# Rebalancing the first layer's normalisation between VectorE and GPSIMD for some batch pairs, with per-pair semaphore counts and a later final statistics chain

A Trainium2 kernel in raw Bass, reviewed for correctness before it was run.

## The reference

~~~python
import numpy as np
import jax
import jax.numpy as jnp
def _softmax(x, axis=-1):
    return jax.nn.softmax(x, axis=axis)
def _gelu(x):
    return jax.nn.gelu(x, approximate=True)
def _silu(x):
    return jax.nn.silu(x)
def _sigmoid(x):
    return jax.nn.sigmoid(x)
def _layernorm(x, axis=-1, eps=1e-05):
    m = jnp.mean(x, axis=axis, keepdims=True)
    v = jnp.var(x, axis=axis, keepdims=True)
    return (x - m) / jnp.sqrt(v + eps)
def _scatter_add(tgt, idx, src, axis=0):
    return tgt.at[idx].add(src)
def _segment_sum(src, seg, n):
    return jax.ops.segment_sum(src, seg, n)
kernel_name = 'mk_cond_seq_d1_seqx_r4_0da689'
def setup_inputs(seed: int=0):
    np.random.seed(seed)
    _w = jnp.asarray
    def _rec_inputs():
        import jax
        import jax.numpy as jnp
        _rk = jax.random.key(seed)
        x = -0.000125 + 0.9999 * jax.random.normal(jax.random.fold_in(_rk, 1), (16, 256, 256), jnp.float32)
        _lenS = 256 - jax.random.randint(jax.random.fold_in(_rk, 7), (16,), 0, max(1, 256 // 4) + 1, jnp.int32)
        _lenS2 = 256 - jax.random.randint(jax.random.fold_in(_rk, 8), (16,), 0, max(1, 256 // 4) + 1, jnp.int32)
        condB_t = jax.random.uniform(jax.random.fold_in(_rk, 11), (16,), jnp.float32, 0.0, 0.983423)
        return (x, condB_t)
    x, condB_t = _rec_inputs()
    def _L0_cond_setup():
        import jax, jax.numpy as jnp
        import numpy as np
        import math
        B, S, D, E = (32, 256, 256, 128)
        def _layer_norm(x, gamma, beta, eps=1e-05):
            mean = jnp.mean(x, axis=(-2, -1), keepdims=True)
            var = jnp.mean(jnp.square(x - mean), axis=(-2, -1), keepdims=True)
            return (x - mean) * jax.lax.rsqrt(var + eps) * gamma + beta
        def _noise_encoding(t, channels):
            half = channels // 2
            freqs = jnp.exp(jnp.arange(half, dtype=jnp.float32) * (-math.log(10000.0) / (half - 1)))
            emb = 5000.0 * t[:, None] * freqs[None, :]
            return jnp.concatenate([jnp.sin(emb), jnp.cos(emb)], axis=1)
        key = jax.random.key(seed)
        ks = jax.random.split(key, 20)
        def lin(k, fan_in, shape):
            return jax.random.normal(k, shape, jnp.float32) / np.sqrt(fan_in)
        inp = {'x': jax.random.normal(ks[0], (B, S, D), jnp.float32), 't': jax.random.uniform(ks[1], (B,), jnp.float32), 'W1': lin(ks[2], E, (E, 4 * E)), 'b1': jnp.zeros((4 * E,), jnp.float32), 'W2': lin(ks[3], 4 * E, (4 * E, 4 * E)), 'b2': jnp.zeros((4 * E,), jnp.float32), 'Wsc': lin(ks[4], 4 * E, (4 * E, D)), 'bsc': jnp.zeros((D,), jnp.float32), 'Wsh': lin(ks[5], 4 * E, (4 * E, D)), 'bsh': jnp.zeros((D,), jnp.float32), 'gamma': jnp.ones((S, D), jnp.float32), 'beta': jnp.zeros((S, D), jnp.float32), 'W_in': lin(ks[6], D, (D, D)), 'b_in': jnp.zeros((D,), jnp.float32), 'W_out': lin(ks[7], D, (D, D)), 'b_out': jnp.zeros((D,), jnp.float32)}
        return inp
    _L0_cond_all = _L0_cond_setup()
    _L0_cond_in = {k: v for k, v in _L0_cond_all.items() if k in ('W1', 'b1', 'W2', 'b2', 'Wsc', 'bsc', 'Wsh', 'bsh', 'gamma', 'beta', 'W_in', 'b_in', 'W_out', 'b_out')}
    del _L0_cond_all
    return {'x': x, 'condB_t': condB_t, 'L0_cond_W1': _L0_cond_in['W1'], 'L0_cond_b1': _L0_cond_in['b1'], 'L0_cond_W2': _L0_cond_in['W2'], 'L0_cond_b2': _L0_cond_in['b2'], 'L0_cond_Wsc': _L0_cond_in['Wsc'], 'L0_cond_bsc': _L0_cond_in['bsc'], 'L0_cond_Wsh': _L0_cond_in['Wsh'], 'L0_cond_bsh': _L0_cond_in['bsh'], 'L0_cond_gamma': _L0_cond_in['gamma'], 'L0_cond_beta': _L0_cond_in['beta'], 'L0_cond_W_in': _L0_cond_in['W_in'], 'L0_cond_b_in': _L0_cond_in['b_in'], 'L0_cond_W_out': _L0_cond_in['W_out'], 'L0_cond_b_out': _L0_cond_in['b_out']}
def reference(x, condB_t, L0_cond_W1, L0_cond_b1, L0_cond_W2, L0_cond_b2, L0_cond_Wsc, L0_cond_bsc, L0_cond_Wsh, L0_cond_bsh, L0_cond_gamma, L0_cond_beta, L0_cond_W_in, L0_cond_b_in, L0_cond_W_out, L0_cond_b_out):
    import jax
    import jax.numpy as jnp
    def _L0_cond_ref(x, t, W1, b1, W2, b2, Wsc, bsc, Wsh, bsh, gamma, beta, W_in, b_in, W_out, b_out):
        import jax, jax.numpy as jnp
        import numpy as np
        import math
        B, S, D, E = (32, 256, 256, 128)
        def _layer_norm(x, gamma, beta, eps=1e-05):
            mean = jnp.mean(x, axis=(-2, -1), keepdims=True)
            var = jnp.mean(jnp.square(x - mean), axis=(-2, -1), keepdims=True)
            return (x - mean) * jax.lax.rsqrt(var + eps) * gamma + beta
        def _noise_encoding(t, channels):
            half = channels // 2
            freqs = jnp.exp(jnp.arange(half, dtype=jnp.float32) * (-math.log(10000.0) / (half - 1)))
            emb = 5000.0 * t[:, None] * freqs[None, :]
            return jnp.concatenate([jnp.sin(emb), jnp.cos(emb)], axis=1)
        h = _noise_encoding(t, E)
        h = jax.nn.silu(h @ W1 + b1)
        h = h @ W2 + b2
        scale = (h @ Wsc + bsc)[:, None, :]
        shift = (h @ Wsh + bsh)[:, None, :]
        out = jax.nn.silu(scale * _layer_norm(x, gamma, beta) + shift)
        out = out @ W_in + b_in
        out = jax.nn.silu(scale * _layer_norm(out, gamma, beta) + shift)
        out = out @ W_out + b_out
        return out + x
    x = _L0_cond_ref(x, condB_t, L0_cond_W1, L0_cond_b1, L0_cond_W2, L0_cond_b2, L0_cond_Wsc, L0_cond_bsc, L0_cond_Wsh, L0_cond_bsh, L0_cond_gamma, L0_cond_beta, L0_cond_W_in, L0_cond_b_in, L0_cond_W_out, L0_cond_b_out)
    return x
_drawn_inputs = setup_inputs
def setup_inputs(seed=0):
    import zlib
    import numpy as np
    out = dict(_drawn_inputs(seed))
    spreads = {'L0_cond_b1': (0.0, 0.1),
     'L0_cond_b2': (0.0, 0.1),
     'L0_cond_bsc': (0.0, 0.1),
     'L0_cond_bsh': (0.0, 0.1),
     'L0_cond_gamma': (1.0, 0.2),
     'L0_cond_beta': (0.0, 0.281),
     'L0_cond_b_in': (0.0, 0.1),
     'L0_cond_b_out': (0.0, 0.1)}
    factors = {}
    for name, (base, spread) in spreads.items():
        noise = np.random.default_rng([zlib.crc32(name.encode()), seed]).standard_normal(out[name].shape)
        drawn = base * np.exp(spread * noise) if base else spread * noise
        out[name] = jnp.asarray(drawn.astype(out[name].dtype))
    for name, factor in factors.items():
        out[name] = (out[name] * factor).astype(out[name].dtype)
    return out
~~~

## The kernel before

This version passed the check below.

~~~python
from contextlib import ExitStack
import math
import numpy as np
import concourse.bass as bass
from concourse import mybir
F32 = mybir.dt.float32
BF16 = mybir.dt.bfloat16
ALU = mybir.AluOpType
ACT = mybir.ActivationFunctionType
AX = mybir.AxisListType
P = 128
B, S, D = 16, 256, 256
E = 128
H = 4 * E
C = D // P
KH = H // P
BP = 2
NP = B // BP
EPS = 1e-5
assert C == 2
GROUPS = ((0, 1), (1, 2), (2, 3), (3, 5), (5, 7), (7, NP))
CHAIN_OF_STEP = {0: 2, 1: 3, 3: 4, 4: 5}
N_WARM = 12
PRODUCTS = ["Y0", "Y1"] + [f"{layer}{p + 2 if layer == 'Y' else p}" for p in range(NP - 2) for layer in "YO"] + [f"O{NP - 2}", f"O{NP - 1}"]
ACCUMULATORS = 3
WARM_AFTER = 4
WARM_BETWEEN = 2
TURN_1 = 6.25
TURN_2 = 17.0 / 512.0
TURN_3 = 2.0 * math.pi - TURN_1 - TURN_2
ROUND = 1.5 * 2.0 ** 23
PI_BELOW = 3.1415925
COL_B1, COL_B2, COL_BSC, COL_BSH, COL_BIN, COL_BOUT = 0, KH, 2 * KH, 2 * KH + C, 2 * KH + 2 * C, 2 * KH + 3 * C
N_BIAS = 2 * KH + 4 * C
COL_FREQ, COL_TURNS, COL_PHASE = 0, 1, 2
def build(nc, x, t, w1, w2, wsc, wsh, biases, gamma, beta, w_in, w_out, enc, out):
    with ExitStack() as ctx:
        def sb(name, shape, dt=F32):
            return ctx.enter_context(nc.sbuf_tensor(name, shape, dt))
        def sem(name):
            return ctx.enter_context(nc.semaphore(name))
        x_sb = sb("x_sb", [P, NP, C, BP, S])
        act1 = sb("act1", [P, NP, C, BP, S])
        act2 = sb("act2", [P, NP, C, BP, S])
        o_sb = sb("o_sb", [P, NP, C, BP, S])
        squares = sb("squares", [P, S], BF16)
        w1_sb = sb("w1_sb", [P, H])
        w2_sb = sb("w2_sb", [P, KH, H])
        wss_sb = sb("wss_sb", [P, KH, 2, D])
        win_sb = sb("win_sb", [P, C, D])
        wout_sb = sb("wout_sb", [P, C, D])
        gamma_sb = sb("gamma_sb", [P, C, S])
        beta_sb = sb("beta_sb", [P, C, S])
        bias_sb = sb("bias_sb", [P, N_BIAS])
        enc_sb = sb("enc_sb", [P, 3])
        t_sb = sb("t_sb", [P, B])
        mean_w = sb("mean_w", [P, P])
        wsum = sb("wsum", [P, C])
        wmean = sb("wmean", [P, C])
        minus_half = sb("minus_half", [P, B])
        zeros = sb("zeros", [P, 512], BF16)
        angle = sb("angle", [P, B])
        turns = sb("turns", [P, B])
        h0 = sb("h0", [P, B])
        h1 = sb("h1", [P, KH, B])
        h2 = sb("h2", [P, KH, B])
        cond = sb("cond", [P, 2, C, B])
        mean_b = sb("mean_b", [P, 1])
        b_in_c = sb("b_in_c", [P, C])
        bn = sb("bn", [P, B, 6])
        part = sb("part", [P, B, 2])
        dev = sb("dev", [P, B])
        dev2 = sb("dev2", [P, B])
        neg_m1 = sb("neg_m1", [P, B])
        var1 = sb("var1", [P, B])
        rstd1 = sb("rstd1", [P, B])
        rowsum = sb("rowsum", [P, NP, C, BP])
        shift2 = sb("shift2", [P, NP, C, BP])
        wrow = sb("wrow", [P, NP, C, BP])
        wrow_sum = sb("wrow_sum", [P, NP, BP])
        sumsq = sb("sumsq", [P, NP, C, BP])
        sumsq_sum = sb("sumsq_sum", [P, NP, BP])
        var2 = sb("var2", [P, NP, BP])
        rstd2 = sb("rstd2", [P, NP, BP])
        big = [ctx.enter_context(nc.psum_tensor(f"big{i}", [P, C, BP * S], F32)) for i in range(ACCUMULATORS)]
        stat1 = ctx.enter_context(nc.psum_tensor("stat1", [P, 512], F32))
        stat2 = ctx.enter_context(nc.psum_tensor("stat2", [P, 512], F32))
        t_in, enc_in, w1_in, bias_in, w2_in = sem("t_in"), sem("enc_in"), sem("w1_in"), sem("bias_in"), sem("w2_in")
        wsc_in, wsh_in, win_in, wout_in = sem("wsc_in"), sem("wsh_in"), sem("win_in"), sem("wout_in")
        gamma_in, beta_in = sem("gamma_in"), sem("beta_in")
        x_in = [sem(f"x_in{p}") for p in range(NP)]
        out_done = sem("out_done")
        enc_step = sem("enc_step")
        zeros_set, consts_set = sem("zeros_set"), sem("consts_set")
        h0_ready, h1_mm, h1_ready = sem("h0_ready"), sem("h1_mm"), sem("h1_ready")
        h2_mm, h2_ready, cond_mm, cond_ready = sem("h2_mm"), sem("h2_ready"), sem("cond_mm"), sem("cond_ready")
        wsum_ready, wmean_ready = sem("wsum_ready"), sem("wmean_ready")
        mean_b_mm, mean_b_ready, b_in_c_ready = sem("mean_b_mm"), sem("mean_b_ready"), sem("b_in_c_ready")
        bn_done, part_ready = sem("bn_done"), sem("part_ready")
        mean1_mm, dev_ready, dev2_ready = sem("mean1_mm"), sem("dev_ready"), sem("dev2_ready")
        negm1_ready, var1_mm, var1_ready = sem("negm1_ready"), sem("var1_mm"), sem("var1_ready")
        rstd1_ready, centred, scaled, z1_ready = sem("rstd1_ready"), sem("centred"), sem("scaled"), sem("z1_ready")
        scaled_first, z1_first_ready = sem("scaled_first"), sem("z1_first_ready")
        act1_ready, mean2_mm, y_mm = sem("act1_ready"), sem("mean2_mm"), sem("y_mm")
        wrow_ready, wrow_sum_ready, sumsq_sum_ready = sem("wrow_ready"), sem("wrow_sum_ready"), sem("sumsq_sum_ready")
        shift2_ready, squared, var2_mm, var2_ready = sem("shift2_ready"), sem("squared"), sem("var2_mm"), sem("var2_ready")
        rstd2_ready, weighted, z2_ready, act2_ready = sem("rstd2_ready"), sem("weighted"), sem("z2_ready"), sem("act2_ready")
        o_mm, o_ready = sem("o_mm"), sem("o_ready")
        def bias_col(col, k=0):
            return bias_sb[:, col + k:col + k + 1]
        def y_slot(p):
            return big[PRODUCTS.index(f"Y{p}") % ACCUMULATORS]
        def o_slot(p):
            return big[PRODUCTS.index(f"O{p}") % ACCUMULATORS]
        def wait_accumulator(pe, name):
            n = PRODUCTS.index(name)
            if n >= ACCUMULATORS:
                last = PRODUCTS[n - ACCUMULATORS]
                q = int(last[1:])
                if last[0] == "Y":
                    pe.wait_ge(weighted, C * BP * (q + 1))
                else:
                    pe.wait_ge(o_ready, C * (q + 1))
        block = ctx.enter_context(nc.Block())
        @block.sync
        def _(sp):
            def load_x(p):
                sp.dma_start(x_sb[:, p], x[p]).then_inc(x_in[p], 16)
            sp.dma_start(t_sb[:], t.rearrange("(a b) -> a b", a=1).to_broadcast([P, B])).then_inc(t_in, 16)
            sp.dma_start(enc_sb[:], enc).then_inc(enc_in, 16)
            sp.dma_start(bias_sb[:], biases).then_inc(bias_in, 16)
            sp.dma_start(w1_sb[:], w1).then_inc(w1_in, 16)
            sp.dma_start(w2_sb[:], w2.rearrange("(k p) n -> p k n", p=P)).then_inc(w2_in, 16)
            load_x(0)
            sp.dma_start(wss_sb[:, :, 0, :], wsc.rearrange("(k p) n -> p k n", p=P)).then_inc(wsc_in, 16)
            sp.dma_start(wss_sb[:, :, 1, :], wsh.rearrange("(k p) n -> p k n", p=P)).then_inc(wsh_in, 16)
            load_x(1)
            sp.dma_start(gamma_sb[:], gamma).then_inc(gamma_in, 16)
            sp.dma_start(beta_sb[:], beta).then_inc(beta_in, 16)
            sp.dma_start(win_sb[:], w_in.rearrange("(k p) n -> p k n", p=P)).then_inc(win_in, 16)
            load_x(2)
            load_x(3)
            sp.dma_start(wout_sb[:], w_out.rearrange("(k p) n -> p k n", p=P)).then_inc(wout_in, 16)
            for p in range(4, NP):
                load_x(p)
            for p in range(NP):
                for c in range(C):
                    sp.wait_ge(o_ready, C * p + c + 1)
                    sp.dma_start(out[p, :, c], o_sb[:, p, c]).then_inc(out_done, 16)
            sp.wait_ge(out_done, 16 * C * NP)
        @block.gpsimd
        def _(pool):
            nc.gpsimd.memset(minus_half[:], -0.5)
            nc.gpsimd.memset(mean_w[:], 1.0 / P).then_inc(consts_set, 1)
            pool.wait_ge(consts_set, 1)
            def layer1_rstd(g):
                lo, hi = BP * GROUPS[g][0], BP * GROUPS[g][1]
                pool.wait_ge(var1_ready, g + 1)
                nc.gpsimd.tensor_tensor(rstd1[:, lo:hi], var1[:, lo:hi], minus_half[:, lo:hi], ALU.pow).then_inc(rstd1_ready, 1)
            def layer1_input(p):
                if p == 0:
                    pool.wait_ge(gamma_in, 16)
                    pool.wait_ge(beta_in, 16)
                pool.wait_ge(centred, p + 1)
                nc.gpsimd.tensor_tensor(act1[:, p, :, 1], act1[:, p, :, 1], gamma_sb[:], ALU.mult).then_inc(scaled, 1)
                pool.wait_ge(scaled, p + 1)
                nc.gpsimd.tensor_tensor(act1[:, p, :, 1], act1[:, p, :, 1], beta_sb[:], ALU.add).then_inc(z1_ready, 1)
            def layer2_rstd(p):
                pool.wait_ge(var2_ready, p + 1)
                nc.gpsimd.tensor_tensor(rstd2[:, p], var2[:, p], minus_half[:, 0:BP], ALU.pow).then_inc(rstd2_ready, 1)
            for p in range(3):
                layer1_rstd(p)
                layer1_input(p)
            layer1_rstd(3)
            for p in range(NP):
                if CHAIN_OF_STEP.get(p + 1, 0) > 3:
                    layer1_rstd(CHAIN_OF_STEP[p + 1])
                layer2_rstd(p)
                if p + 3 < NP:
                    layer1_input(p + 3)
        @block.scalar
        def _(act):
            nc.scalar.preload_act_table_set("silu_and_others")
            act.wait_ge(enc_step, 8)
            nc.scalar.activation(h0[:], angle[:], ACT.Sin).then_inc(h0_ready, 1)
            act.wait_ge(h1_mm, 1)
            act.wait_ge(bias_in, 16)
            for k in range(KH):
                nc.scalar.activation(h1[:, k], big[0][:, 0, k * B:(k + 1) * B], ACT.Silu,
                                     bias=bias_col(COL_B1, k)).then_inc(h1_ready, 1)
            def modulated_silu(buf, p, b, c, **kw):
                i = BP * p + b
                return nc.scalar.activation(buf[:, c, b], buf[:, c, b], ACT.Silu, bias=cond[:, 1, c, i:i + 1],
                                            scale=cond[:, 0, c, i:i + 1], **kw)
            def activate1(p):
                act.wait_ge(z1_ready, p + 1)
                act.wait_ge(z1_first_ready, p + 1)
                for c in range(C):
                    for b in range(BP):
                        modulated_silu(act1[:, p], p, b, c,
                                       accum_out=rowsum[:, p, c, b:b + 1]).then_inc(act1_ready, 1)
            def square2(p):
                act.wait_ge(shift2_ready, p + 1)
                for c in range(C):
                    act.wait_ge(y_mm, C * p + c + 1)
                    for b in range(BP):
                        if C * BP * p + BP * c + b:
                            act.wait_ge(squared, C * BP * p + BP * c + b)
                        nc.scalar.activation(squares[:], y_slot(p)[:, c, b * S:(b + 1) * S], ACT.Square,
                                             bias=shift2[:, p, c, b:b + 1],
                                             accum_out=sumsq[:, p, c, b:b + 1]).then_inc(squared, 1)
            def activate2(p):
                for b in range(BP):
                    act.wait_ge(z2_ready, BP * p + b + 1)
                    for c in range(C):
                        modulated_silu(act2[:, p], p, b, c).then_inc(act2_ready, 1)
            act.wait_ge(cond_ready, 1)
            activate1(0)
            activate1(1)
            for p in range(NP):
                square2(p)
                if p > 0:
                    activate2(p - 1)
                if p + 2 < NP:
                    activate1(p + 2)
            activate2(NP - 1)
        @block.vector
        def _(dve):
            nc.vector.memset(zeros[:], 0.0).then_inc(zeros_set, 1)
            dve.wait_ge(t_in, 16)
            dve.wait_ge(enc_in, 16)
            nc.vector.tensor_scalar(angle[:], t_sb[:], 5000.0, enc_sb[:, COL_FREQ:COL_FREQ + 1],
                                    ALU.mult, ALU.mult).then_inc(enc_step, 1)
            dve.wait_ge(enc_step, 1)
            nc.vector.tensor_scalar(turns[:], angle[:], 1.0 / (2.0 * math.pi), enc_sb[:, COL_TURNS:COL_TURNS + 1],
                                    ALU.mult, ALU.add).then_inc(enc_step, 1)
            dve.wait_ge(enc_step, 2)
            nc.vector.tensor_scalar(turns[:], turns[:], ROUND, -ROUND, ALU.add, ALU.add).then_inc(enc_step, 1)
            for n, part_of_turn in enumerate((TURN_1, TURN_2, TURN_3)):
                dve.wait_ge(enc_step, 3 + n)
                nc.vector.scalar_tensor_tensor(angle[:], turns[:], -part_of_turn, angle[:],
                                               ALU.mult, ALU.add).then_inc(enc_step, 1)
            dve.wait_ge(enc_step, 6)
            nc.vector.tensor_scalar(angle[:], angle[:], enc_sb[:, COL_PHASE:COL_PHASE + 1], PI_BELOW,
                                    ALU.add, ALU.min).then_inc(enc_step, 1)
            dve.wait_ge(enc_step, 7)
            nc.vector.tensor_scalar(angle[:], angle[:], -PI_BELOW, None, ALU.max).then_inc(enc_step, 1)
            def stats1(p):
                dve.wait_ge(x_in[p], 16)
                for b in range(BP * p, BP * (p + 1)):
                    nc.vector.bn_stats(bn[:, b], x_sb[:, p, :, b % BP]).then_inc(bn_done, 1)
                for b in range(BP * p, BP * (p + 1)):
                    dve.wait_ge(bn_done, b + 1)
                    nc.vector.bn_aggr(part[:, b], bn[:, b]).then_inc(part_ready, 1)
            def stats1_deviation(g):
                lo, hi = BP * GROUPS[g][0], BP * GROUPS[g][1]
                dve.wait_ge(mean1_mm, g + 1)
                nc.vector.tensor_tensor(dev[:, lo:hi], part[:, lo:hi, 0], stat1[:, lo:hi], ALU.subtract).then_inc(dev_ready, 1)
                nc.vector.tensor_scalar(neg_m1[:, lo:hi], stat1[:, lo:hi], -1.0, None, ALU.mult).then_inc(negm1_ready, 1)
                dve.wait_ge(dev_ready, g + 1)
                nc.vector.tensor_tensor(dev2[:, lo:hi], dev[:, lo:hi], dev[:, lo:hi], ALU.mult).then_inc(dev2_ready, 1)
            def stats1_variance(g):
                lo, hi = BP * GROUPS[g][0], BP * GROUPS[g][1]
                dve.wait_ge(var1_mm, g + 1)
                nc.vector.tensor_scalar(var1[:, lo:hi], stat1[:, lo:hi], EPS, None, ALU.add).then_inc(var1_ready, 1)
            def group_of(p):
                return next(n for n, (lo, hi) in enumerate(GROUPS) if lo <= p < hi)
            def centre1(p):
                dve.wait_ge(rstd1_ready, group_of(p) + 1)
                dve.wait_ge(negm1_ready, group_of(p) + 1)
                i = BP * p + 1
                nc.vector.tensor_scalar(act1[:, p, :, 1], x_sb[:, p, :, 1], neg_m1[:, i:i + 1], rstd1[:, i:i + 1],
                                        ALU.add, ALU.mult).then_inc(centred, 1)
            def weigh_first(p):
                if p == 0:
                    dve.wait_ge(gamma_in, 16)
                    dve.wait_ge(beta_in, 16)
                dve.wait_ge(negm1_ready, group_of(p) + 1)
                nc.vector.scalar_tensor_tensor(act1[:, p, :, 0], x_sb[:, p, :, 0], neg_m1[:, BP * p:BP * p + 1], gamma_sb[:],
                                               ALU.add, ALU.mult).then_inc(scaled_first, 1)
                dve.wait_ge(rstd1_ready, group_of(p) + 1)
                dve.wait_ge(scaled_first, p + 1)
                nc.vector.scalar_tensor_tensor(act1[:, p, :, 0], act1[:, p, :, 0], rstd1[:, BP * p:BP * p + 1], beta_sb[:],
                                               ALU.mult, ALU.add).then_inc(z1_first_ready, 1)
            def mean2_partial(p):
                dve.wait_ge(act1_ready, C * BP * (p + 1))
                nc.vector.tensor_tensor(wrow[:, p], rowsum[:, p], wmean[:].unsqueeze(2).to_broadcast([P, C, BP]),
                                        ALU.mult).then_inc(wrow_ready, 1)
                dve.wait_ge(wrow_ready, p + 1)
                nc.vector.tensor_tensor(wrow_sum[:, p], wrow[:, p, 0], wrow[:, p, 1], ALU.add).then_inc(wrow_sum_ready, 1)
            def mean_shift2(p):
                dve.wait_ge(mean2_mm, p + 1)
                nc.vector.tensor_tensor(shift2[:, p], b_in_c[:].unsqueeze(2).to_broadcast([P, C, BP]),
                                        stat2[:, 0:BP].unsqueeze(1).to_broadcast([P, C, BP]),
                                        ALU.subtract).then_inc(shift2_ready, 1)
            def variance2(p):
                dve.wait_ge(var2_mm, p + 1)
                nc.vector.tensor_scalar(var2[:, p], stat2[:, 0:BP], float(P) / (S * D), EPS,
                                        ALU.mult, ALU.add).then_inc(var2_ready, 1)
            def sum_squares2(p):
                dve.wait_ge(squared, C * BP * (p + 1))
                nc.vector.tensor_tensor(sumsq_sum[:, p], sumsq[:, p, 0], sumsq[:, p, 1], ALU.add).then_inc(sumsq_sum_ready, 1)
            def weight2(p):
                for c in range(C):
                    for b in range(BP):
                        nc.vector.scalar_tensor_tensor(act2[:, p, c, b], y_slot(p)[:, c, b * S:(b + 1) * S],
                                                       shift2[:, p, c, b:b + 1], gamma_sb[:, c],
                                                       ALU.add, ALU.mult).then_inc(weighted, 1)
            def normalise2(p):
                dve.wait_ge(rstd2_ready, p + 1)
                dve.wait_ge(weighted, C * BP * (p + 1))
                for b in range(BP):
                    nc.vector.scalar_tensor_tensor(act2[:, p, :, b], act2[:, p, :, b], rstd2[:, p, b:b + 1],
                                                   beta_sb[:], ALU.mult, ALU.add).then_inc(z2_ready, 1)
            def finish(p):
                for c in range(C):
                    dve.wait_ge(o_mm, C * p + c + 1)
                    nc.vector.scalar_tensor_tensor(o_sb[:, p, c].rearrange("q b s -> q (b s)"), o_slot(p)[:, c],
                                                   bias_col(COL_BOUT, c),
                                                   x_sb[:, p, c].rearrange("q b s -> q (b s)"),
                                                   ALU.add, ALU.add).then_inc(o_ready, 1)
            stats1(0)
            stats1_deviation(0)
            stats1_variance(0)
            dve.wait_ge(bias_in, 16)
            dve.wait_ge(h2_mm, 1)
            nc.vector.tensor_tensor(h2[:], big[1][:, 0, 0:KH * B].rearrange("p (k b) -> p k b", k=KH),
                                    bias_sb[:, COL_B2:COL_B2 + KH].unsqueeze(2).to_broadcast([P, KH, B]),
                                    ALU.add).then_inc(h2_ready, 1)
            centre1(0)
            stats1(1)
            weigh_first(0)
            stats1_deviation(1)
            dve.wait_ge(mean_b_mm, 1)
            nc.vector.tensor_scalar(mean_b[:], stat2[:, 0:1], 1.0 / C, None, ALU.mult).then_inc(mean_b_ready, 1)
            dve.wait_ge(win_in, 16)
            nc.vector.tensor_reduce(wsum[:], win_sb[:], AX.X, ALU.add).then_inc(wsum_ready, 1)
            dve.wait_ge(mean_b_ready, 1)
            nc.vector.tensor_scalar(b_in_c[:], bias_sb[:, COL_BIN:COL_BIN + C], mean_b[:, 0:1], None,
                                    ALU.subtract).then_inc(b_in_c_ready, 1)
            dve.wait_ge(wsum_ready, 1)
            nc.vector.tensor_scalar(wmean[:], wsum[:], float(P) / (S * D), None, ALU.mult).then_inc(wmean_ready, 1)
            stats1(2)
            stats1_variance(1)
            dve.wait_ge(cond_mm, 1)
            nc.vector.tensor_tensor(cond[:].rearrange("p a c b -> p (a c) b"),
                                    big[2][:, 0, 0:2 * C * B].rearrange("p (k b) -> p k b", k=2 * C),
                                    bias_sb[:, COL_BSC:COL_BSC + 2 * C].unsqueeze(2).to_broadcast([P, 2 * C, B]),
                                    ALU.add).then_inc(cond_ready, 1)
            stats1_deviation(2)
            centre1(1)
            weigh_first(1)
            dve.wait_ge(wmean_ready, 1)
            dve.wait_ge(b_in_c_ready, 1)
            mean2_partial(0)
            stats1(3)
            stats1_variance(2)
            mean_shift2(0)
            stats1(4)
            centre1(2)
            mean2_partial(1)
            weigh_first(2)
            mean_shift2(1)
            stats1_deviation(3)
            sum_squares2(0)
            stats1(5)
            weight2(0)
            stats1_variance(3)
            variance2(0)
            mean2_partial(2)
            centre1(3)
            normalise2(0)
            mean_shift2(2)
            sum_squares2(1)
            weigh_first(3)
            weight2(1)
            centre1(4)
            variance2(1)
            mean2_partial(3)
            stats1(6)
            normalise2(1)
            mean_shift2(3)
            stats1_deviation(4)
            weigh_first(4)
            sum_squares2(2)
            weight2(2)
            stats1_variance(4)
            variance2(2)
            finish(0)
            mean2_partial(4)
            centre1(5)
            weigh_first(5)
            stats1(7)
            normalise2(2)
            sum_squares2(3)
            weight2(3)
            for p in range(4, NP):
                mean_shift2(p)
                if CHAIN_OF_STEP.get(p):
                    stats1_deviation(CHAIN_OF_STEP[p])
                finish(p - 3)
                if CHAIN_OF_STEP.get(p):
                    stats1_variance(CHAIN_OF_STEP[p])
                variance2(p - 1)
                if p + 2 < NP:
                    centre1(p + 2)
                    weigh_first(p + 2)
                if p + 1 < NP:
                    mean2_partial(p + 1)
                normalise2(p - 1)
                sum_squares2(p)
                weight2(p)
            variance2(NP - 1)
            finish(NP - 3)
            normalise2(NP - 1)
            finish(NP - 2)
            finish(NP - 1)
        @block.tensor
        def _(pe):
            def warm(n):
                for _ in range(n):
                    nc.tensor.matmul(big[2][:, 1], zeros[:, 0:P], zeros[:], start=True, stop=True)
            def mean1(g):
                lo, hi = BP * GROUPS[g][0], BP * GROUPS[g][1]
                if g > 0:
                    pe.wait_ge(var1_ready, g)
                pe.wait_ge(part_ready, hi)
                nc.tensor.matmul(stat1[:, lo:hi], mean_w[:], part[:, lo:hi, 0], start=True, stop=True).then_inc(mean1_mm, 1)
            def variance1(g):
                lo, hi = BP * GROUPS[g][0], BP * GROUPS[g][1]
                pe.wait_ge(negm1_ready, g + 1)
                pe.wait_ge(dev2_ready, g + 1)
                nc.tensor.matmul(stat1[:, lo:hi], mean_w[:], part[:, lo:hi, 1], start=True, stop=False)
                nc.tensor.matmul(stat1[:, lo:hi], mean_w[:], dev2[:, lo:hi], start=False, stop=True).then_inc(var1_mm, 1)
            def product(acc, w, act_in, c, chunk_wait=None):
                for k in range(C):
                    if chunk_wait is not None:
                        chunk_wait(k)
                    mm = nc.tensor.matmul(acc[:, c], w[:, k, c * P:(c + 1) * P],
                                          act_in[:, k].rearrange("p b s -> p (b s)"),
                                          start=(k == 0), stop=(k == C - 1))
                return mm
            def mean2(p):
                pe.wait_ge(wrow_sum_ready, p + 1)
                if p == 0:
                    pe.wait_ge(mean_b_ready, 1)
                elif p == 1:
                    pe.wait_ge(shift2_ready, 1)
                else:
                    pe.wait_ge(var2_ready, p - 1)
                nc.tensor.matmul(stat2[:, 0:BP], mean_w[:], wrow_sum[:, p], start=True, stop=True).then_inc(mean2_mm, 1)
            def variance2(p):
                if p < NP - 1:
                    pe.wait_ge(shift2_ready, p + 2)
                else:
                    pe.wait_ge(var2_ready, p)
                pe.wait_ge(sumsq_sum_ready, p + 1)
                nc.tensor.matmul(stat2[:, 0:BP], mean_w[:], sumsq_sum[:, p], start=True, stop=True).then_inc(var2_mm, 1)
            def layer2(p, c):
                if c == 0:
                    wait_accumulator(pe, f"O{p}")
                    pe.wait_ge(act2_ready, C * BP * (p + 1))
                    if p == 0:
                        pe.wait_ge(wout_in, 16)
                product(o_slot(p), wout_sb, act2[:, p], c).then_inc(o_mm, 1)
            pe.wait_ge(zeros_set, 1)
            warm(N_WARM)
            pe.wait_ge(h0_ready, 1)
            pe.wait_ge(w1_in, 16)
            for n in range(KH):
                mm = nc.tensor.matmul(big[0][:, 0, n * B:(n + 1) * B], w1_sb[:, n * P:(n + 1) * P], h0[:], start=True, stop=True)
            mm.then_inc(h1_mm, 1)
            warm(4)
            pe.wait_ge(h1_ready, KH)
            pe.wait_ge(w2_in, 16)
            pe.wait_ge(consts_set, 1)
            for n in range(KH):
                for k in range(KH):
                    mm = nc.tensor.matmul(big[1][:, 0, n * B:(n + 1) * B], w2_sb[:, k, n * P:(n + 1) * P], h1[:, k],
                                          start=(k == 0), stop=(k == KH - 1))
                warm(WARM_BETWEEN)
                if n == 1:
                    mean1(0)
                if n == 2:
                    variance1(0)
            mm.then_inc(h2_mm, 1)
            pe.wait_ge(bias_in, 16)
            for c in range(C):
                mm = nc.tensor.matmul(stat2[:, 0:1], mean_w[:], bias_col(COL_BIN, c), start=(c == 0), stop=(c == C - 1))
            mm.then_inc(mean_b_mm, 1)
            warm(2)
            pe.wait_ge(h2_ready, 1)
            pe.wait_ge(wsc_in, 16)
            pe.wait_ge(wsh_in, 16)
            for n in range(2 * C):
                for k in range(KH):
                    mm = nc.tensor.matmul(big[2][:, 0, n * B:(n + 1) * B], wss_sb[:, k, n // C, (n % C) * P:(n % C + 1) * P],
                                          h2[:, k], start=(k == 0), stop=(k == KH - 1))
                if n < 2 * C - 1:
                    warm(WARM_BETWEEN)
                if n == 1:
                    mean1(1)
                if n == 2:
                    variance1(1)
            mm.then_inc(cond_mm, 1)
            warm(WARM_AFTER)
            pe.wait_ge(win_in, 16)
            mean1(2)
            pe.wait_ge(cond_ready, 1)
            for p in range(NP):
                wait_accumulator(pe, f"Y{p}")
                product(y_slot(p), win_sb, act1[:, p], 0,
                        lambda k: pe.wait_ge(act1_ready, C * BP * p + BP * (k + 1))).then_inc(y_mm, 1)
                if p == 0:
                    variance1(2)
                elif CHAIN_OF_STEP.get(p):
                    mean1(CHAIN_OF_STEP[p])
                mean2(p)
                product(y_slot(p), win_sb, act1[:, p], 1).then_inc(y_mm, 1)
                if p > 0 and CHAIN_OF_STEP.get(p):
                    variance1(CHAIN_OF_STEP[p])
                if p > 0:
                    variance2(p - 1)
                if p >= 2:
                    layer2(p - 2, 0)
                    if p == NP - 1:
                        variance2(p)
                    layer2(p - 2, 1)
            for p in range(NP - 2, NP):
                layer2(p, 0)
                layer2(p, 1)
def kernel(x, condB_t, L0_cond_W1, L0_cond_b1, L0_cond_W2, L0_cond_b2, L0_cond_Wsc, L0_cond_bsc, L0_cond_Wsh,
           L0_cond_bsh, L0_cond_gamma, L0_cond_beta, L0_cond_W_in, L0_cond_b_in, L0_cond_W_out, L0_cond_b_out):
    import concourse.bacc as bacc
    from concourse.bass_utils import run_bass_kernel_spmd
    def cols(a):
        return np.asarray(a).reshape(-1, P).T
    def features_first(a):
        return np.ascontiguousarray(np.asarray(a).T.reshape(C, P, S).transpose(1, 0, 2))
    half = E // 2
    freqs = np.exp(np.arange(half, dtype=np.float32) * np.float32(-math.log(10000.0) / (half - 1)))
    enc = np.zeros((P, 3), np.float32)
    enc[:, COL_FREQ] = np.tile(freqs, 2)
    enc[half:, COL_TURNS] = 0.25
    enc[half:, COL_PHASE] = math.pi / 2
    arrays = {
        "x": np.ascontiguousarray(np.asarray(x).reshape(NP, BP, S, C, P).transpose(0, 4, 3, 1, 2)),
        "t": np.ascontiguousarray(condB_t),
        "w1": np.ascontiguousarray(L0_cond_W1),
        "w2": np.ascontiguousarray(L0_cond_W2),
        "wsc": np.ascontiguousarray(L0_cond_Wsc),
        "wsh": np.ascontiguousarray(L0_cond_Wsh),
        "biases": np.ascontiguousarray(np.concatenate(
            [cols(a) for a in (L0_cond_b1, L0_cond_b2, L0_cond_bsc, L0_cond_bsh, L0_cond_b_in, L0_cond_b_out)], axis=1)),
        "gamma": features_first(L0_cond_gamma),
        "beta": features_first(L0_cond_beta),
        "w_in": np.ascontiguousarray(L0_cond_W_in),
        "w_out": np.ascontiguousarray(L0_cond_W_out),
        "enc": enc,
    }
    nc = bacc.Bacc("TRN2", target_bir_lowering=False, num_devices=1)
    args = {n: nc.dram_tensor(f"{n}_dram", a.shape, mybir.dt.from_np(a.dtype), kind="ExternalInput").ap()
            for n, a in arrays.items()}
    out = nc.dram_tensor("out_dram", (NP, P, C, BP, S), F32, kind="ExternalOutput").ap()
    build(nc, out=out, **args)
    r = run_bass_kernel_spmd(nc, [{f"{n}_dram": a for n, a in arrays.items()}], core_ids=[0])
    got = r.results[0]["out_dram"]
    return np.ascontiguousarray(got.transpose(0, 3, 4, 2, 1)).reshape(B, S, D)
~~~

## The change

For the batch pairs named in `POOL_ONLY`, both batches of the first layer norm take the route so far used only for batch 1: VectorE centres and scales by the reciprocal deviation, then GPSIMD applies gamma and beta. This takes two `scalar_tensor_tensor` passes per pair off VectorE in its busiest stretch. The helpers `pool_batches`, `pool_count` and `dve_count` turn the old `p + 1` wait values into running counts for a mixed split. The last statistics group moves from step 4 to step 5, and `stats1(7)` is issued a little earlier.

~~~diff
--- before.py
+++ after.py
@@ -18,10 +18,11 @@
 NP = B // BP
 EPS = 1e-5
 assert C == 2
 GROUPS = ((0, 1), (1, 2), (2, 3), (3, 5), (5, 7), (7, NP))
-CHAIN_OF_STEP = {0: 2, 1: 3, 3: 4, 4: 5}
+CHAIN_OF_STEP = {0: 2, 1: 3, 3: 4, 5: 5}
 N_WARM = 12
+POOL_ONLY = (4, 5)
 PRODUCTS = ["Y0", "Y1"] + [f"{layer}{p + 2 if layer == 'Y' else p}" for p in range(NP - 2) for layer in "YO"] + [f"O{NP - 2}", f"O{NP - 1}"]
 ACCUMULATORS = 3
 WARM_AFTER = 4
 WARM_BETWEEN = 2
@@ -107,8 +108,14 @@
         rstd2_ready, weighted, z2_ready, act2_ready = sem("rstd2_ready"), sem("weighted"), sem("z2_ready"), sem("act2_ready")
         o_mm, o_ready = sem("o_mm"), sem("o_ready")
         def bias_col(col, k=0):
             return bias_sb[:, col + k:col + k + 1]
+        def pool_batches(p):
+            return range(BP) if p in POOL_ONLY else range(1, BP)
+        def pool_count(p):
+            return sum(len(pool_batches(q)) for q in range(p))
+        def dve_count(p):
+            return BP * p - pool_count(p)
         def y_slot(p):
             return big[PRODUCTS.index(f"Y{p}") % ACCUMULATORS]
         def o_slot(p):
             return big[PRODUCTS.index(f"O{p}") % ACCUMULATORS]
@@ -160,12 +167,14 @@
             def layer1_input(p):
                 if p == 0:
                     pool.wait_ge(gamma_in, 16)
                     pool.wait_ge(beta_in, 16)
-                pool.wait_ge(centred, p + 1)
-                nc.gpsimd.tensor_tensor(act1[:, p, :, 1], act1[:, p, :, 1], gamma_sb[:], ALU.mult).then_inc(scaled, 1)
-                pool.wait_ge(scaled, p + 1)
-                nc.gpsimd.tensor_tensor(act1[:, p, :, 1], act1[:, p, :, 1], beta_sb[:], ALU.add).then_inc(z1_ready, 1)
+                for n, b in enumerate(pool_batches(p)):
+                    pool.wait_ge(centred, pool_count(p) + n + 1)
+                    nc.gpsimd.tensor_tensor(act1[:, p, :, b], act1[:, p, :, b], gamma_sb[:], ALU.mult).then_inc(scaled, 1)
+                for n, b in enumerate(pool_batches(p)):
+                    pool.wait_ge(scaled, pool_count(p) + n + 1)
+                    nc.gpsimd.tensor_tensor(act1[:, p, :, b], act1[:, p, :, b], beta_sb[:], ALU.add).then_inc(z1_ready, 1)
             def layer2_rstd(p):
                 pool.wait_ge(var2_ready, p + 1)
                 nc.gpsimd.tensor_tensor(rstd2[:, p], var2[:, p], minus_half[:, 0:BP], ALU.pow).then_inc(rstd2_ready, 1)
             for p in range(3):
@@ -192,10 +201,10 @@
                 i = BP * p + b
                 return nc.scalar.activation(buf[:, c, b], buf[:, c, b], ACT.Silu, bias=cond[:, 1, c, i:i + 1],
                                             scale=cond[:, 0, c, i:i + 1], **kw)
             def activate1(p):
-                act.wait_ge(z1_ready, p + 1)
-                act.wait_ge(z1_first_ready, p + 1)
+                act.wait_ge(z1_ready, pool_count(p + 1))
+                act.wait_ge(z1_first_ready, dve_count(p + 1))
                 for c in range(C):
                     for b in range(BP):
                         modulated_silu(act1[:, p], p, b, c,
                                        accum_out=rowsum[:, p, c, b:b + 1]).then_inc(act1_ready, 1)
@@ -267,20 +276,21 @@
                 return next(n for n, (lo, hi) in enumerate(GROUPS) if lo <= p < hi)
             def centre1(p):
                 dve.wait_ge(rstd1_ready, group_of(p) + 1)
                 dve.wait_ge(negm1_ready, group_of(p) + 1)
-                i = BP * p + 1
-                nc.vector.tensor_scalar(act1[:, p, :, 1], x_sb[:, p, :, 1], neg_m1[:, i:i + 1], rstd1[:, i:i + 1],
-                                        ALU.add, ALU.mult).then_inc(centred, 1)
+                for b in pool_batches(p):
+                    i = BP * p + b
+                    nc.vector.tensor_scalar(act1[:, p, :, b], x_sb[:, p, :, b], neg_m1[:, i:i + 1], rstd1[:, i:i + 1],
+                                            ALU.add, ALU.mult).then_inc(centred, 1)
             def weigh_first(p):
                 if p == 0:
                     dve.wait_ge(gamma_in, 16)
                     dve.wait_ge(beta_in, 16)
                 dve.wait_ge(negm1_ready, group_of(p) + 1)
                 nc.vector.scalar_tensor_tensor(act1[:, p, :, 0], x_sb[:, p, :, 0], neg_m1[:, BP * p:BP * p + 1], gamma_sb[:],
                                                ALU.add, ALU.mult).then_inc(scaled_first, 1)
                 dve.wait_ge(rstd1_ready, group_of(p) + 1)
-                dve.wait_ge(scaled_first, p + 1)
+                dve.wait_ge(scaled_first, dve_count(p + 1))
                 nc.vector.scalar_tensor_tensor(act1[:, p, :, 0], act1[:, p, :, 0], rstd1[:, BP * p:BP * p + 1], beta_sb[:],
                                                ALU.mult, ALU.add).then_inc(z1_first_ready, 1)
             def mean2_partial(p):
                 dve.wait_ge(act1_ready, C * BP * (p + 1))
@@ -380,18 +390,17 @@
             stats1(6)
             normalise2(1)
             mean_shift2(3)
             stats1_deviation(4)
-            weigh_first(4)
             sum_squares2(2)
             weight2(2)
             stats1_variance(4)
             variance2(2)
             finish(0)
+            stats1(7)
             mean2_partial(4)
             centre1(5)
             weigh_first(5)
-            stats1(7)
             normalise2(2)
             sum_squares2(3)
             weight2(3)
             for p in range(4, NP):
@@ -403,9 +412,10 @@
                     stats1_variance(CHAIN_OF_STEP[p])
                 variance2(p - 1)
                 if p + 2 < NP:
                     centre1(p + 2)
-                    weigh_first(p + 2)
+                    if p + 2 not in POOL_ONLY:
+                        weigh_first(p + 2)
                 if p + 1 < NP:
                     mean2_partial(p + 1)
                 normalise2(p - 1)
                 sum_squares2(p)
~~~

## The check

The check is the build for the chip, then a run in the instruction-level simulator with its race detector on. The run must end, and the outputs must be finite and agree with the reference within bounds. The ways it can end:

A. it passes
B. a data race: two accesses to the same memory (SBUF, PSUM or DRAM) that nothing orders, a PSUM bank conflict among them
C. a semaphore race: a wait that different increments can meet, or an increment or clear that is not ordered with a wait and can change what the wait sees
D. deadlock or hang: instructions wait on each other for ever, whether the build finds the cycle, the simulator stops, or the run times out
E. NaN or inf turns up in an output or on the way
F. wrong values: finite, but they differ from the reference by more than the check allows
G. a read of memory that was never written or still holds another tile's data, or an access out of bounds
H. the build refuses the kernel: no space, an operand or instruction that the hardware rules do not allow, or a check of the builder such as low-precision accumulation
I. the chip stops the program with an error

## The review, before the run

**Counts.** With `POOL_ONLY = (4, 5)`, `pool_count(0..8)` is 0, 1, 2, 3, 4, 6, 8, 9, 10. `dve_count(0..8)` is 0, 1, 2, 3, 4, 4, 4, 5, 6. These values assume that `weigh_first` runs for pairs 0, 1, 2, 3, 6 and 7 only, six times in all.

**Calls of `weigh_first`.** The straight-line VectorE schedule calls it for 0, 1, 2 and 3. The call for 4 is deleted. After `finish(0)` the new text reads `stats1(7)`, `mean2_partial(4)`, `centre1(5)`, `weigh_first(5)`. The guard `if p + 2 not in POOL_ONLY` exists only in the loop that starts at p = 4, so it covers pairs 6 and 7. `weigh_first(5)` therefore still runs although pair 5 is in `POOL_ONLY`, making seven calls. This is the place that deserves the least trust.

**Buffer `act1[:, 5, :, 0]`.** Three parties now touch it in the first layer norm:
- `centre1(5)` on VectorE writes it for b = 0 and increments `centred` to 7.
- GPSIMD `layer1_input(5)` waits for `centred` 7 and 8, multiplies in place by gamma, then adds beta.
- `weigh_first(5)` on VectorE writes it from `x_sb`, then reads and rewrites it with `rstd1` and `beta_sb`.

Before its first write, `weigh_first(5)` waits only for `negm1_ready` 5, already met by `stats1_deviation(4)`. Nothing waits for `centred`, `scaled` or `z1_ready`, so the write is unordered with GPSIMD's read-modify-write. It is also unordered with `centre1(5)`'s own write. Elsewhere the kernel guards even same-engine rewrites of one buffer, as with `squared` around `squares` on ScalarE.

**Inside `weigh_first(5)`.** Its second instruction waits for `scaled_first` at `dve_count(6)` = 4, which `weigh_first(3)` already met; its own increment is the fifth. The read of the first instruction's result is therefore unguarded. The Trainium skill's page "VectorE: DVE Perf Modes" says the pipeline drain does not make a same-engine read-after-write safe.

**Downstream.** `activate1(5)` waits for `z1_first_ready` 4, so that wait does not cover `weigh_first(5)`. The extra increment shifts later counts: `activate1(6)` waits for 5, which pair 5 supplies, and `activate1(7)` waits for 6, which pair 6 supplies. The `scaled_first` waits of pairs 6 and 7 are short by one too.

**Could something fail earlier?** Pair 4 is sound. `centre1(4)` takes `centred` to 6, GPSIMD waits for 5 and 6, and `activate1(4)` waits for `z1_ready` 6 and `z1_first_ready` 4. Two `scaled` increments in flight on one in-order stream follow the pattern of `bn_done`.

**Deadlock.** Step 3 keeps chain 4. GPSIMD takes `layer1_rstd(4)` at its p = 2, before `layer1_input(5)`, and VectorE has issued `stats1_variance(4)` before `centre1(5)`. Chain 5 runs at PE step 5, VectorE step 5 and GPSIMD p = 4, ahead of `layer1_input(7)`; `centre1(7)` comes after `stats1_variance(5)` in VectorE's step 5. `mean1(5)` needs `part_ready` 16, and `stats1(7)` now precedes that. No cycle is found.

**PSUM.** `stat1` is still ordered by `var1_ready`, `negm1_ready` and `dev2_ready`. `stat2` and the three accumulators keep their waits.

**Shapes, space and initialisation.** The b = 0 slices have the same shape as b = 1. No buffer is added, and every operand of the extra pass has been written.

**Numerics.** Either route alone gives the same normalised input. Both together on pair 5 would also give wrong values, but the race detector should report the unordered accesses first.

A 1%, B 93%, C 3%, D 1%, E 0%, F 2%, G 0%, H 0%, I 0%.

Forecast: B.

## The result

The version failed with a data race.

~~~text
RaceCondition: Single-core race (core 0)
WRITE(act1) without proper synchronization with prior op WRITE(act1) which is DVE instruction #120, but this WRITE is only synchronized with DVE instructions through #118.
Prior Instruction I-604 : DVE TensorScalarPtr wait:S[negm1_ready]>=5 out=[dt.float32@act1_set+5120:[[8192, 128], [512, 2], [1, 256]]] in=[dt.float32@x_sb_set+5120:[[8192, 128], [512, 2], [1, 256]], dt.float32@neg_m1_set+10:[[16, 128], [1, 1]], dt.float32@rstd1_set+10:[[16, 128], [1, 1]]] op0=AluOpType.add reverse0=False op1=AluOpType.mult reverse1=False apply_transpose=False is_tensor_scalar_addr=False is_scalar_tensor_tensor=False is_tensor_tensor_scan=False negate_second_output=False  update:S[centred]++1
Current Instruction I-607 : DVE TensorScalarPtr wait:S[negm1_ready]>=5 out=[dt.float32@act1_set+5120:[[8192, 128], [512, 2], [1, 256]]] in=[dt.float32@x_sb_set+5120:[[8192, 128], [512, 2], [1, 256]], dt.float32@neg_m1_set+10:[[16, 128], [1, 1]], dt.float32@gamma_sb_set:[[512, 128], [1, 512]]] op0=AluOpType.add reverse0=False op1=AluOpType.mult reverse1=False apply_transpose=False is_tensor_scalar_addr=False is_scalar_tensor_tensor=True is_tensor_tensor_scan=False negate_second_output=False  update:S[scaled_first]++1
~~~

## The repair

A later version passed the same check. Against the failing version:

~~~diff
--- before.py
+++ after.py
@@ -21,7 +21,7 @@
 GROUPS = ((0, 1), (1, 2), (2, 3), (3, 5), (5, 7), (7, NP))
 CHAIN_OF_STEP = {0: 2, 1: 3, 3: 4, 5: 5}
 N_WARM = 12
-POOL_ONLY = (4, 5)
+POOL_ONLY = (4, 6)
 PRODUCTS = ["Y0", "Y1"] + [f"{layer}{p + 2 if layer == 'Y' else p}" for p in range(NP - 2) for layer in "YO"] + [f"O{NP - 2}", f"O{NP - 1}"]
 ACCUMULATORS = 3
 WARM_AFTER = 4
~~~

## Why

**Fault.** The change gives each pair one of two routes for batch 0. Pairs in `POOL_ONLY` get it from `centre1` on VectorE, followed by GPSIMD. The other pairs get it from `weigh_first` on VectorE.

`pool_batches(p)` makes that choice for `centre1` and for GPSIMD's `layer1_input`. The choice of whether to call `weigh_first` is made separately: by the guard `if p + 2 not in POOL_ONLY:` in the loop, and by hand in the straight-line schedule before it. With `POOL_ONLY = (4, 5)` the hand-written part drops `weigh_first(4)` but keeps `weigh_first(5)`. Pair 5 therefore takes both routes.

**How the message arises.** `act1` holds 8192 elements per partition, and one pair takes C·BP·S = 1024. Offset 5120 is thus pair 5, batch 0, with step 512 over the two chunks. Both instructions in the message write that slice.

- The prior one reads `neg_m1` and `rstd1` at offset 10 = BP·5 + 0. It updates `centred`, so it is `centre1(5)` for b = 0.
- The current one reads the same `neg_m1` column and `gamma_sb`. It updates `scaled_first`, so it is the first instruction of `weigh_first(5)`.
- Both show the wait `negm1_ready>=5`, because `group_of(5)` is 4. That wait says nothing about `centred`.

The figure 118 follows by counting in code order: `mean2_partial(4)` issues two instructions just before `centre1(5)`, whose b = 0 instruction is #120. They are then #118, the product that updates `wrow_ready`, and #119, the sum. The wait `dve.wait_ge(wrow_ready, p + 1)` between them reaches furthest: the later waits on `rstd1_ready` and `negm1_ready` at 5 cover older VectorE instructions. VectorE has then waited through #118, and #120 is still unordered when the second write comes.

**What follows from the same call.** GPSIMD also multiplies and adds in place on that slice, with nothing ordering it against `weigh_first(5)`. The second instruction of `weigh_first(5)` waits for `dve_count(6)` = 4, while its own first instruction makes the fifth increment. `activate1(5)` waits for only four `z1_first_ready`. These are readings of the code. The run stopped at the pair printed and does not show which of them would also be reported.

**Repair.** One line changes: `POOL_ONLY = (4, 6)`. It makes the set agree with the calls already present.

- `weigh_first(4)` is absent and the guard skips pair 6, so the calls are for 0, 1, 2, 3, 5 and 7.
- `pool_batches(5)` is now only batch 1, so `centre1(5)` and GPSIMD no longer touch batch 0 of pair 5.
- `dve_count(1..8)` becomes 1, 2, 3, 4, 4, 5, 5, 6. `weigh_first(5)` waits for 5 and `weigh_first(7)` for 6, each its own increment.
- `pool_count(1..8)` becomes 1, 2, 3, 4, 6, 7, 9, 10, which matches `centred`: 5 and 6 for pair 4, 7 for pair 5, 8 and 9 for pair 6, 10 for pair 7.

This cures the fault. One route, `weigh_first(5)`, is left to write the slice before the activation, and no wait was merely added to satisfy the checker. Deleting the call `weigh_first(5)` and keeping `(4, 5)` should also make the set and the calls agree (not run).

The move of the last chain, `CHAIN_OF_STEP = {0: 2, 1: 3, 3: 4, 5: 5}`, and the earlier `stats1(7)` stay in the version that passed. They have nothing to do with the fault.

## On a chip

It could do harm on a chip: GPSIMD's two passes and `weigh_first(5)` on VectorE both rewrite batch 0 of pair 5 with no semaphore between them, so gamma or beta can be applied twice or values lost, depending on timing. This rests on the code and on the Trainium skill's page "Trainium Architecture — The Big Picture", which says that engines run in parallel and synchronise only through semaphores. Whether the two VectorE writes named in the message would themselves land out of order is not shown.

## The review in hindsight

The review was right in letter and cause. The deciding step was listing the calls of `weigh_first` against `POOL_ONLY`: "`weigh_first(5)` therefore still runs although pair 5 is in `POOL_ONLY`, making seven calls." It then looked for a wait on `centred` before the first write, found only `negm1_ready` 5, and noted that the write is "also unordered with `centre1(5)`'s own write". That is the pair the tool printed.

One sentence is too firm. "Both together on pair 5 would also give wrong values" depends on order: if `weigh_first(5)` ran wholly after GPSIMD's two passes and before `activate1(5)`, with its second instruction seeing the first's result, it would recompute the slice from `x_sb` and leave the right result. "Could" was as far as the code goes. This did not affect the forecast.

## What to carry to other kernels

When a set or flag moves work between engines, list every call of the old and new routes, hand-written prologue calls included, and check that each item takes exactly one route. Compare the real number of calls with the number the count helpers assume: here seven `weigh_first` calls stood against a final `dve_count` of six. Two VectorE writes to one SBUF slice also need a wait that covers the earlier one, or an explicit drain between them; the race detector did not accept program order there.
